# Gated graph neural network over batched node features and an adjacency matrix

A Trainium2 kernel in raw Bass, and a series of changes to it. Each change is traced through the code, then its result is given.

The kernel takes the batches in groups of four, two slots of two batches each, and runs a normalised input layer followed by STEPS = 5 gated update steps per slot. Each round after the first two, which use direct products, multiplies by the adjacency matrix through seven block products, K_A0 to K_S4, on fp16 high and low parts; the products accumulate in the PSUM banks ps_a, ps_b and ps_c. The scalar engine copies banks into m_sum, rounds values to fp16 and evaluates the sigmoid and tanh, the vector engine forms remainders, sums and the new state, gpsimd computes moments, and the sync queue issues the transposing DMAs. Nothing is scheduled automatically: counting semaphores order all engines, and prod_done rises by KS = 7 per round, so a wait names a product by its position in the order of issue.

## The inputs

The reference program's inputs, by name, type and shape:

~~~text
x: float32 [16, 1024, 128]
adj: float32 [1024, 1024]
L0_gnn_weight: float32 [128, 128]
L0_gnn_bias: float32 [128]
L1_gnn_w3_w: float32 [128, 256]
L1_gnn_w3_b: float32 [128]
L1_gnn_u3_w: float32 [128, 128]
L1_gnn_u3_b: float32 [128]
L1_gnn_w4_w: float32 [128, 256]
L1_gnn_w4_b: float32 [128]
L1_gnn_w5_w: float32 [128, 256]
L1_gnn_w5_b: float32 [128]
L1_gnn_u5_w: float32 [128, 128]
L1_gnn_u5_b: float32 [128]
~~~

## The kernel

This version passes the check below. Parts that the changes do not touch are left out, as marked.

~~~python
import concourse.bass as bass
from concourse import mybir
from contextlib import ExitStack
def gnn_kernel(nc, x, adj, w0, b0, w3, b3, u3, c3, w4, b4, w5, b5, u5, c5, out):
    F32 = mybir.dt.float32
    F16 = mybir.dt.float16
    I32 = mybir.dt.int32
    ACT = mybir.ActivationFunctionType
    ALU = mybir.AluOpType
    BATCHES, NODES, D = x.shape
    P = 128
    BLOCKS = NODES // P
    HALF = NODES // 2
    HB = BLOCKS // 2
    GROUPS = BATCHES // 4
    STEPS = 5
    END = STEPS - 1
    ROUNDS = 2 + 2 * STEPS
    EPS = 1e-5
    K_A0, K_S1, K_S2, K_A1, K_S3, K_B1, K_S4 = range(7)
    KS = 7
    STEP_ORDER = (K_A0, K_S1, K_S2, K_A1, K_S3, K_B1, K_S4)
    LAYER_ORDER = (K_A0, K_S1, K_S2, K_S3, K_A1, K_B1, K_S4)
    FIRST_ORDER = (K_A0, K_A1, K_S1, K_S2, K_S3, K_B1, K_S4)
    K_Y12 = KS
    DIRECT = ((0, K_A0, K_A1), (2, K_A0, K_A1), (3, K_Y12, K_S4), (1, K_Y12, K_S4))
    DIRECT_RANK = {0: 0, 2: 1, 3: 2, 1: 3}
    PLACE = {K_A0: 0, K_A1: 1, K_B1: 3, K_S2: 4, K_S4: 5, K_S3: 6, K_S1: 7}
    QUARTERS = (0, 3, 2, 1)
    POS = {0: 0, 3: 1, 2: 2, 1: 3}
    SIDES = (slice(0, 4, 3), slice(1, 3))
    SCALE16 = 1024.0
    TOP_EXP = 12
    M_SCALE = 2.0 ** -21
    M_EXP = 10 - 21
    EXP_UNIT = float(1 << 23)
    LEAST_EXP = 37.0
    NEWTON_STEPS = 3
    MOMENT_OPS = 6 + 4 * NEWTON_STEPS
    OPENING_OPS = 5 + 3 * NEWTON_STEPS
    RSQRT_GUESS = float(0x5F3759DF)
# ... lines 42 to 45 left out
    with ctx:
        def sb(name, shape, dt=F32):
            return ctx.enter_context(nc.sbuf_tensor(name, shape, dt))
        def two(name, shape, dt=F32):
            return [sb(f"{name}_{s}", shape, dt) for s in range(2)]
        def bank(name):
            return ctx.enter_context(nc.psum_tensor(name, [P, HALF], F32))
        def sem(name):
            return ctx.enter_context(nc.semaphore(name))
# ... lines 55 to 74 left out
        GATES, CAND = range(2)
# ... lines 76 to 81 left out
        BZ, BR, BV = range(3)
# ... lines 83 to 91 left out
        nx_hi = sb("nx_hi", [P, 8, HB, D], F16)
        nx_lo = sb("nx_lo", [P, 8, HB, D], F16)
        ny_hi = sb("ny_hi", [P, 8, HB, D], F16)
        ny_lo = sb("ny_lo", [P, 8, HB, D], F16)
        n16_hi = [s16_hi.rearrange("p q (b d) -> p q b d", b=HB), ny_hi]
        n16_lo = [s16_lo.rearrange("p q (b d) -> p q b d", b=HB), ny_lo]
        END_PLACE = ((0, 1, 2, 3), (0, 4, 2, 7))
        END_PARTS = ((slice(0, 2), slice(2, 4)), (slice(0, 8, 4), slice(2, 8, 5)))
        xr = [sb(f"xr{k}", [P, 2 * BLOCKS, D])[:, :, :] for k in range(3)]
        xr.append(area[:, 3, :, :].rearrange("p q n -> p (q n)").rearrange("p (b d) -> p b d", d=D))
        ysc = sb("ysc", [P, 2 * BLOCKS, D])
        m_hi = sb("m_hi", [P, 4, HALF], F16)
        m_lo = sb("m_lo", [P, 4, HALF], F16)
# ... lines 105 to 123 left out
        U_BANK = {0: ps_u[0], 3: ps_u[1], 2: ps_u[2], 1: ps_u[0]}
        V_BANK = {0: ps_v[0], 3: ps_v[1], 2: ps_v[0], 1: ps_v[1]}
        L_BANK = {0: ps_v[0], 3: ps_v[1], 2: ps_u[0], 1: ps_u[1]}
        END_BANK = {0: ps_u[0], 3: ps_u[1], 2: ps_u[2], 1: ps_a}
        ps_adj = ps_u + ps_v
        P_BANK = {K_A0: ps_a, K_S1: ps_c, K_S2: ps_a, K_A1: ps_b, K_S3: ps_a, K_B1: ps_a, K_S4: ps_c}
        OPENS = (K_A0, K_S1, K_A1)
# ... lines 131 to 165 left out
        l0_done = sem("l0_done")
        end_done = sem("end_done")
        minus_done = sem("minus_done")
        last_hi_in = [sem(f"last_hi_in{q}") for q in range(4)]
        last_lo_in = [sem(f"last_lo_in{q}") for q in range(4)]
        last_part_done = sem("last_part_done")
        kept_done = sem("kept_done")
        moved_done = sem("moved_done")
        last_h_done = sem("last_h_done")
        evac_done = sem("evac_done")
        m_hi_done = sem("m_hi_done")
        h16_hi_done = sem("h16_hi_done")
        s16_hi_done = sem("s16_hi_done")
        r_ready = sem("r_ready")
# ... lines 180 to 214 left out
        T_ROWS = {K_A0: A11, K_A1: A12, K_Y12: A21, K_S4: A22, K_S1: A11, K_S2: t2_rows, K_S3: A21, K_B1: A12}
        T_ORDER = (K_A0, K_A1, K_Y12, K_S4, K_S1, K_S2, K_S3, K_B1)
        def t_block(half, k):
            return y12[half] if k == K_Y12 else (t_hi, t_lo)[half][:, k, :, :]
        T_RANK = {k: n for n, k in enumerate(T_ORDER)}
        T_SUMMED = {K_S1: 1, K_S2: 2, K_S3: 3, K_B1: 4}
# ... lines 221 to 233 left out
        def final(p):
            return p == GROUPS - 1
        def layer_before(p, t, slot):
# ... lines 237 to 240 left out
            return None
        def n_step(p, t, slot):
            return 2 * STEPS * p + 2 * t + slot
        def n_sum(p, t, slot):
            return 2 * END * p + 2 * t + slot
        def n_layer(p, slot):
            return 2 * p + slot
        def in_ny(p, slot):
            return slot == (0 if p > 0 else 1)
        def g_step(p, t, slot):
            return ROUNDS * p + 2 + 2 * t + slot + (slot + 1 if t == END and not final(p) else 0)
        def g_layer(p, slot):
            return slot if p == 0 else ROUNDS * (p - 1) + 10 + 2 * slot
        def made(g, k, order=STEP_ORDER):
            return KS * g + order.index(k) + 1
        def made_direct(g, q):
            return KS * (g + 1) if DIRECT_RANK[q] == 3 else KS * g + DIRECT_RANK[q] + 1
        def step_of(s):
            p, rest = divmod(s, 2 * STEPS)
            return p, rest // 2, rest % 2
        def order_of(p, t, slot):
            return FIRST_ORDER if p == 0 and t == 0 and slot == 0 else STEP_ORDER
        def sums_made(s):
            p, t, slot = step_of(s)
            return n_sum(p, t, slot) + 1 if t < END else 2 * END * (p + 1)
        def steps_ahead(p, t, slot, dt, to_slot):
            return t == dt and slot == to_slot and not final(p)
        def moments(e, p, layer, slot):
# ... lines 269 to 282 left out
            wait_apart(2)
            e.tensor_scalar(g[:, :], g[:, :], 0.25, None, ALU.mult).then_inc(op, 1)
            e.wait_ge(op, c + 3)
            e.tensor_tensor(v[:, :], v[:, :], g[:, :], op=ALU.add).then_inc(op, 1)
            wait_apart(4)
            e.tensor_scalar(r[:, :].bitcast(I32), v[:, :].bitcast(I32), -0.5, RSQRT_GUESS, ALU.mult, ALU.add)
            e.tensor_scalar(g[:, :], v[:, :], 0.5, None, ALU.mult).then_inc(op, 1)
            for k in range(NEWTON_STEPS):
                last_by = SCALE16 if k == NEWTON_STEPS - 1 else 1.0
# ... lines 292 to 331 left out
        def n_place_free(e, p, layer, slot, part):
            ks = ((K_A0, K_A1), (K_B1,), (K_S1, K_S2), (K_S3, K_S4))[part]
            if layer == 0 and slot == 1 and p > 0:
                e.wait_ge(prod_done, max(made(g_layer(p, 0), k, LAYER_ORDER) for k in ks))
            elif layer == 0 and p > 1:
                e.wait_ge(prod_done, KS * (g_step(p - 1, 0, 0) + 1))
                e.wait_ge(out_ready, 4 * (p - 1))
            elif layer == 0 and p > 0:
                e.wait_ge(prod_done, KS * (g_step(0, 0, 1) + 1))
                for k in range(2):
                    e.wait_ge(first_in[1][k], 4 * 16)
            elif layer == 1 and slot == 0 and p > 0:
                e.wait_ge(prod_done, max(made(g_layer(p, 1), k, LAYER_ORDER) for k in ks))
            elif layer == 1 and slot == 1 and p > 0:
                e.wait_ge(prod_done, max(made(g_step(p - 1, END, 1), k) for k in ks))
            elif layer == 1 and slot == 1:
                e.wait_ge(prod_done, KS * (g_layer(0, 1) + 1))
        block = ctx.enter_context(nc.Block())
        @block.sync
        def _(sp):
            def batches(p, slot):
                return slice(4 * p + 2 * slot, 4 * p + 2 * slot + 2)
            def load_x(p, slot):
                n = n_layer(p, slot)
                if n == 3:
                    sp.wait_ge(t_lo_done, (KS + 1) * HB)
                if n >= 4:
                    sp.wait_ge(stored[n % 4], 16 * (n // 4))
                sp.dma_start(xr[n % 4].rearrange("p (n b) d -> p n (b d)", n=2),
                             x_dram[:, batches(p, slot), :]).then_inc(x_loaded[n % 4], 16)
            def store(p, slot):
                n = n_layer(p, slot)
                sp.wait_ge(out_ready, 2 * n + 2)
                sp.dma_start(out_dram[:, batches(p, slot), :],
                             xr[n % 4].rearrange("p (n b) d -> p n (b d)", n=2)
                             ).then_inc(stored[n % 4], 16)
            def turn(p, t, slot, g):
                s, e = n_step(p, t, slot), n_sum(p, t, slot)
                if t == 0 and slot == 0:
                    for k in range(2):
                        sp.wait_ge(first_in[1][k], 4 * 16 * (p + 1))
                for k, hi_done, hi, lo_done, lo in (
                        (K_A0, (h16_hi_done, 2 * s + 1), h16_hi[slot][:, 0, :],
                         (h16_lo_done, 2 * s + 1), h16_lo[slot][:, 0, :]),
                        (K_S1, (s16_hi_done, 2 * e + 1), s16_hi[:, 0, :], (s16_lo_done, 2 * e + 1), s16_lo[:, 0, :]),
                        (K_S2, (s16_hi_done, 2 * e + 1), s16_hi[:, 1, :], (s16_lo_done, 2 * e + 1), s16_lo[:, 1, :]),
                        (K_A1, (h16_hi_done, 2 * s + 2), h16_hi[slot][:, 1, :],
                         (h16_lo_done, 2 * s + 2), h16_lo[slot][:, 1, :]),
                        (K_S3, (s16_hi_done, 2 * e + 2), s16_hi[:, 2, :], (s16_lo_done, 2 * e + 2), s16_lo[:, 2, :]),
                        (K_B1, (h16_hi_done, 2 * s + 1), h16_hi[slot][:, 3, :],
                         (h16_lo_done, 2 * s + 1), h16_lo[slot][:, 3, :]),
                        (K_S4, (s16_hi_done, 2 * e + 2), s16_hi[:, 3, :], (s16_lo_done, 2 * e + 2), s16_lo[:, 3, :])):
                    sp.wait_ge(prod_done, made(g, k))
                    sp.wait_ge(*hi_done)
                    sp.dma_start_transpose(nx_hi[:, PLACE[k], :, :], hi).then_inc(turned_hi[k], 16)
                    sp.wait_ge(*lo_done)
                    sp.dma_start_transpose(nx_lo[:, PLACE[k], :, :], lo).then_inc(turned_lo[k], 16)
            def turn_end(p, slot):
                s = n_step(p, END, slot)
                if slot == 0:
                    for k in (K_S1, K_S2, K_S3, K_S4):
                        sp.wait_ge(turned_hi[k], 16 * 2 * END * (p + 1))
                        sp.wait_ge(turned_lo[k], 16 * 2 * END * (p + 1))
                else:
                    for k in range(2):
                        sp.wait_ge(first_in[0][k], 4 * 16 * (p + 2))
                for q in QUARTERS:
                    done, place = 2 * s + 1 + POS[q] // 2, END_PLACE[slot][q]
                    if slot == 1 and q != 2:
                        sp.wait_ge(prod_done, made(g_step(p + 1, 0, 0), {0: K_A0, 3: K_S1, 1: K_S2}[q]))
                    sp.wait_ge(h16_hi_done, done)
                    sp.dma_start_transpose(n16_hi[slot][:, place, :, :], h16_hi[slot][:, q, :]
                                           ).then_inc(last_hi_in[q] if final(p) else end_hi_in[q // 2], 16)
                    sp.wait_ge(h16_lo_done, done)
                    sp.dma_start_transpose(n16_lo[slot][:, place, :, :], h16_lo[slot][:, q, :]
                                           ).then_inc(last_lo_in[q] if final(p) else end_lo_in[q // 2], 16)
            def turn_first(p, slot):
                n = n_layer(p, slot)
                if p > 0:
                    for k in range(2):
                        sp.wait_ge(end_hi_in[k], 2 * 16 * (n - 1))
                        sp.wait_ge(end_lo_in[k], 2 * 16 * (n - 1))
                for q in range(4):
                    for done, source, dest in ((n_hi_done[1], ny_hi if in_ny(p, slot) else nx_hi, h16_hi[slot]),
                                               (n_lo_done[1], ny_lo if in_ny(p, slot) else nx_lo, h16_lo[slot])):
                        sp.wait_ge(done, 4 * n + 1 + q // 2)
                        sp.dma_start_transpose(dest[:, q, :].rearrange("p (b n) -> p b n", b=HB),
                                               flat(source[:, q, :, :])).then_inc(first_in[slot][q // 2], 16)
            load_x(0, 0)
            for b in range(BLOCKS):
                sp.dma_start(adj_in[:, b, :], adj_dram[b, :, :]).then_inc(adj_in_done[b], 16)
            load_x(0, 1)
            def layer(p, slot):
# ... lines 425 to 428 left out
            def step(p, t, slot):
# ... lines 430 to 443 left out
                        turn_end(p, 0)
                    else:
                        turn_first(p + 1, 0)
                elif t == END:
                    turn(p, t - 1, 1, g)
                elif slot == 1:
                    turn(p, t, 0, g)
                elif t > 0:
                    turn(p, t - 1, 1, g)
            all_rounds(layer, step)
            n = n_layer(GROUPS - 1, 0)
            for k, batch in enumerate((1, 0)):
                sp.wait_ge(out_ready, 2 * n + 1 + k)
                sp.dma_start(out_dram[:, BATCHES - 4 + batch, :], xr[n % 4][:, BLOCKS * batch:BLOCKS * (batch + 1), :
                                                                            ].rearrange("p b d -> p (b d)")
                             ).then_inc(stored[n % 4], 16)
            n = n_layer(GROUPS - 1, 1)
            for q in QUARTERS:
                sp.wait_ge(out_ready, 2 * n + 1 + POS[q])
                sp.dma_start(out_dram[:, BATCHES - 2 + q // 2, (q % 2) * HB * D:(q % 2 + 1) * HB * D],
                             flat(quarter(xr[n % 4], q))).then_inc(stored[n % 4], 16)
            for k in range(4):
                sp.wait_ge(stored[k], 16 * (GROUPS // 2 + {n % 4: 3, (n - 1) % 4: 1}.get(k, 0)))
        @block.gpsimd
        def _(pool):
            pool.memset(ones[:, :], 1.0)
            pool.memset(ident[:, :], 0.0).then_inc(ident_done, 1)
            pool.wait_ge(ident_done, 1)
            pool.affine_select(out=ident[:, :], in_=ident[:, :], compare_op=ALU.not_equal, fill=1.0, base=0,
                               pattern=[[-1, P]], channel_multiplier=1).then_inc(ident_done, 1)
            def scale_weights():
                pool.wait_ge(top_ready, 1)
                pool.wait_ge(w_maxed, 1)
                nc.gpsimd.tensor_scalar(w_max[:, 3:5], w_max[:, 3:5], 1.0 / SCALE16, None, ALU.mult)
                nc.gpsimd.tensor_scalar(w_max[:, 0:3], w_max[:, 0:3], m_inv[:, :], 1.0, ALU.mult, ALU.mult
                                        ).then_inc(w_op, 1)
                pool.wait_ge(w_op, 1)
                nc.gpsimd.tensor_scalar(w_max[:, 1:2], w_max[:, 1:2], w_max[:, 0:1], None, ALU.max)
                nc.gpsimd.tensor_scalar(w_max[:, 2:3], w_max[:, 2:3], w_max[:, 4:5], None, ALU.max
# ... lines 483 to 499 left out
            def bias_x(p, slot):
                n = n_layer(p, slot)
                pool.wait_ge(b0_in, 16)
                pool.wait_ge(y_ready[0], 4 * n + 4)
                pool.dma_start(xr[n % 4], b0_rows[:, :].unsqueeze(1).to_broadcast([P, 2 * BLOCKS, D]),
                               accum_op=ALU.add).then_inc(x_biased[slot], 16)
            def normalise_late(slot):
                n = n_layer(0, slot)
                pool.wait_ge(moment_op[1], MOMENT_OPS * (n + 1))
                pool.wait_ge(n_lo_done[slot], 8 - 4 * slot)
                for b in range(2 * HB, 4 * HB):
                    last = nc.gpsimd.tensor_scalar(ysc[:, b, :], xr[n][:, b, :], rstd[slot][:, b:b + 1],
                                                   shift[slot][:, b:b + 1], ALU.mult, ALU.add)
                last.then_inc(y_late_op, 1)
                pool.wait_ge(y_late_op, slot + 1)
                nc.gpsimd.tensor_scalar(ysc[:, 2 * HB:4 * HB, :], ysc[:, 2 * HB:4 * HB, :], 0.0, None, ALU.max
                                        ).then_inc(y_late_done, 1)
# ... lines 517 to 521 left out
            for slot in range(2):
                normalise_late(slot)
            pool.wait_ge(top_spread, 1)
            nc.gpsimd.tensor_scalar(minus_ident, ident[:, :], -1.0, None, ALU.mult).then_inc(minus_done, 1)
            for p in range(1, GROUPS):
                for slot in range(2):
                    moments(pool, p, 0, slot)
                for slot in range(2):
                    bias_x(p, slot)
                for slot in range(2):
                    moments(pool, p, 1, slot)
        @block.tensor
        def _(pe):
            pe.wait_ge(ident_done, 2)
            def transpose_rows(k, js=range(HB)):
                for j in js:
                    unit = HB * T_RANK[k] + j
                    if k in T_SUMMED:
                        pe.wait_ge(t_sum_done, T_SUMMED[k])
                    else:
                        pe.wait_ge(adj_in_done[j + (HB if k in (K_Y12, K_S4) else 0)], 16)
                    if unit >= len(ps_adj):
                        pe.wait_ge(t_hi_done, unit - len(ps_adj) + 1)
# ... lines 545 to 549 left out
            def transpose_weights():
                pe.wait_ge(w_scaled, 1)
                pe.wait_ge(t_lo_done, HB * (T_RANK[K_S1] + 1))
                pe.wait_ge(m_lo_done, 3)
                for k in range(1, 6):
# ... lines 555 to 557 left out
            def block_product(k, a_hi, a_lo, js=range(HB)):
# ... lines 559 to 564 left out
                if js[-1] == HB - 1:
                    last.then_inc(prod_done, 1)
            def bank_free(g, k):
                if g == 2 and k in (K_A0, K_A1):
                    pe.wait_ge(m_lo_done, 4 * g - (1 if k == K_A0 else 0))
                elif k == K_A0 and g > 0:
                    pe.wait_ge(m_lo_done, 4 * (g - 1) + 1 + POS[2])
                elif k == K_S1 and g > 0:
                    pe.wait_ge(c_done, 3 * g)
                elif k == K_S2:
                    pe.wait_ge(evac_done, 3 * g + 1)
                elif k == K_S3:
                    pe.wait_ge(evac_done, 3 * g + 2)
                elif k == K_B1:
# ... lines 579 to 581 left out
            def direct_product(g, q):
# ... lines 583 to 588 left out
                for half, k in enumerate(DIRECT[DIRECT_RANK[q]][1:]):
# ... lines 590 to 593 left out
                    for j in range(HB):
                        for n, (a, b) in enumerate(((ny_hi, 0), (ny_hi, 1), (ny_lo, 0))):
                            last = nc.tensor.matmul(o[:, :], a[:, 4 * g + q - q % 2 + half, j, :],
                                                    t_block(b, k)[:, j, :], start=(half == 0 and j == 0 and n == 0),
                                                    stop=(half == 1 and j == HB - 1 and n == 2))
                last.then_inc(prod_done, KS - 3 if DIRECT_RANK[q] == 3 else 1)
            def split_count(n, k):
                return 4 * n + {K_A0: 1, K_A1: 1, K_B1: 2, K_S1: 3, K_S2: 3, K_S3: 4, K_S4: 4}[k]
# ... lines 602 to 616 left out
            def step_product(p, t, slot, k):
                bank_free(g_step(p, t, slot), k)
                if p == 0 and t == 0 and slot == 0:
                    pe.wait_ge(t_hi_done, HB * (T_RANK[k] + 1))
                    pe.wait_ge(t_lo_done, HB * (T_RANK[k] + 1))
                if t == 0:
                    n = n_layer(p, slot)
                    pe.wait_ge(n_hi_done[1], split_count(n, k))
                    pe.wait_ge(n_lo_done[1], split_count(n, k))
                else:
                    e = n_sum(p, t - 1, slot)
                    pe.wait_ge(turned_hi[k], 16 * (e + 1))
                    pe.wait_ge(turned_lo[k], 16 * (e + 1))
                if t == 0 and in_ny(p, slot):
                    block_product(k, ny_hi, ny_lo)
                else:
                    block_product(k, nx_hi, nx_lo)
# ... lines 634 to 667 left out
            def layer(p, slot):
# ... lines 669 to 685 left out
                elif p == 0:
# ... lines 687 to 689 left out
                    pe.wait_ge(t_hi_done, HB * (T_RANK[K_S2] + 1))
                    pe.wait_ge(t_lo_done, HB * (T_RANK[K_S2] + 1))
                    for q in QUARTERS:
                        layer_out(0, 0, q)
# ... lines 694 to 709 left out
            def step(p, t, slot):
# ... lines 711 to 715 left out
                else:
                    if s > 0:
                        pe.wait_ge(cand_ready, 4 * s)
                        pe.wait_ge(z_ready, 4 * s)
                    for q in QUARTERS[3:] if p == 0 and t == 0 else QUARTERS:
                        layer_out(*before, q)
                if order_of(p, t, slot) == FIRST_ORDER:
                    step_product(p, t, slot, K_A1)
                    step_product(p, t, slot, K_S1)
                    step_product(p, t, slot, K_S2)
                else:
                    step_product(p, t, slot, K_S1)
                    step_product(p, t, slot, K_S2)
                    step_product(p, t, slot, K_A1)
                step_product(p, t, slot, K_S3)
                if t == 0:
# ... lines 732 to 737 left out
                if s > 0:
                    pe.wait_ge(z_ready, 4 * s)
                u_product(slot, 0)
                u_product(slot, 3)
# ... lines 742 to 748 left out
                z_product(s, 3)
                pe.wait_ge(z_ready, 4 * s + 1)
                u_product(slot, 1)
                r_product(g, 1)
# ... lines 753 to 757 left out
            s = n_step(GROUPS - 1, END, 1)
            v_product(s, 2)
            v_product(s, 1)
            pe.wait_ge(z_ready, 4 * s + 4)
            pe.wait_ge(minus_done, 1)
            def turn_kept(q):
                pe.wait_ge(kept_done, POS[q] + 1)
                for k in range(HB):
                    c = slice(k * P, (k + 1) * P)
                    nc.tensor.matmul(END_BANK[q][:, c], h[1][:, q, c], minus_ident, start=(k == 0), stop=True,
                                     skip_group_check=(k > 0))
            def turn_moved(q):
                pe.wait_ge(moved_done, POS[q] + 1)
                for k in range(HB):
# ... lines 772 to 774 left out
                last.then_inc(end_done, 1)
            def turn_state(q):
                pe.wait_ge(last_h_done, POS[q] + 1)
                for k in range(HB):
                    c = slice(k * P, (k + 1) * P)
                    last = nc.tensor.transpose(END_BANK[q][:, c], cand[:, q, c], ident[:, :])
                last.then_inc(end_done, 1)
            turn_state(0)
            turn_kept(2)
            turn_state(3)
            turn_kept(1)
            turn_moved(2)
            turn_moved(1)
        @block.scalar
        def _(act):
            act.dma_start(w_raw[:, L0, :], w0).then_inc(w0_in, 16)
            nc.scalar.preload_act_table(ACT.Sigmoid)
            act.wait_ge(adj_in_done[HB - 1], 16)
# ... lines 793 to 824 left out
            def normalise(p, layer, slot, quarters=range(4)):
                n = n_layer(p, slot)
                act.wait_ge(moment_op[layer], MOMENT_OPS * (n + 1))
                if quarters[0] == 0:
                    ysc_free(p, layer, slot)
                source = xr[n % 4]
                for q in quarters:
                    for b in range(HB * q, HB * (q + 1)):
                        last = nc.scalar.activation(ysc[:, b, :], source[:, b, :], ACT.Relu,
                                                    bias=shift[slot][:, b:b + 1], scale=rstd[slot][:, b:b + 1])
                    last.then_inc(y_ready[layer], 3 if p == 0 and layer == 1 and q == 1 else 1)
            def round_n(p, layer, slot, part):
                n, dest = n_layer(p, slot), nx_hi if layer == 1 and not in_ny(p, slot) else ny_hi
                rows4 = ysc[:, :, :].rearrange("p (q b) d -> p q (b d)", q=4)
                dest8 = dest[:, :, :, :].rearrange("p k b d -> p k (b d)")
                if part < 2:
                    act.wait_ge(y_ready[layer], 4 * n + 2 * part + 2)
                else:
                    act.wait_ge(n_sum_done[layer], 4 * n + part + 1)
                if p == 0 and layer == 1 and part == 1:
                    act.wait_ge(y_late_done, slot + 1)
                n_place_free(act, p, layer, slot, part)
                at = ((slice(0, 2), slice(0, 2)), (slice(3, 4), slice(3, 4)) if layer == 0 else
                      (slice(2, 4), slice(2, 4)), (slice(0, 4, 3), slice(4, 8, 3)), (slice(1, 3), slice(5, 7)))[part]
                if layer == 0 and p == 0:
                    at = (slice(2 * part, 2 * part + 2), slice(4 * slot + 2 * part, 4 * slot + 2 * part + 2))
                nc.scalar.activation(dest8[:, at[1], :], rows4[:, at[0], :], ACT.Copy
                                     ).then_inc(n_hi_done[layer], 2 if layer == 0 and p == 0 else 1)
            def round_h(s, slot, side):
                act.wait_ge(h_ready, 2 * s + side + 1)
                nc.scalar.activation(h16_hi[slot][:, SIDES[side], :], h[slot][:, SIDES[side], :], ACT.Copy
                                     ).then_inc(h16_hi_done, 1)
            def round_s(p, t, slot, part):
                e = n_sum(p, t, slot)
                act.wait_ge(s_done, 4 * e + 2 * part + 2)
                for k in ((K_S1, K_S2), (K_S3, K_S4))[part]:
                    if e > 0:
                        act.wait_ge(turned_hi[k], 16 * e)
                if p > 0 and t == 0 and slot == 0:
                    act.wait_ge(out_ready, 4 * p - 2)
                nc.scalar.activation(s16_hi[:, 2 * part:2 * part + 2, :], state_sum[:, 2 * part:2 * part + 2, :],
                                     ACT.Copy).then_inc(s16_hi_done, 1)
            def evacuate(g, s, n, order=STEP_ORDER):
                k, q = ((K_A0, 0), (K_S2, 1), (K_S3, 3))[n]
                act.wait_ge(prod_done, made(g, k, order))
                if s > 0:
                    act.wait_ge(h_ready, 2 * (s - 1) + 1 + POS[q] // 2)
                if g > 2:
                    act.wait_ge(m_lo_done, 4 * (g - 1) + POS[q] + 1)
                nc.scalar.activation(m_sum[:, q, :], ps_a[:, :], ACT.Copy).then_inc(evac_done, 1)
            def round_m(g, q, order=STEP_ORDER):
                if g < 2:
                    if g == 1:
                        act.wait_ge(l0_done, POS[q] + 1)
                    act.wait_ge(prod_done, made_direct(g, q))
                    source = direct_bank(g, q)[:, :]
                elif q == 2:
                    act.wait_ge(prod_done, made(g, K_B1, order))
                    source = ps_a[:, :]
                else:
                    act.wait_ge(c_done, 3 * g + {0: 1, 3: 2, 1: 3}[q])
                    source = m_sum[:, q, :]
                nc.scalar.activation(m_hi[:, q, :], source, ACT.Copy, scale=M_SCALE).then_inc(m_hi_done, 1)
            def candidate(s, q):
                act.wait_ge(v_done, 4 * s + POS[q] + 1)
                nc.scalar.activation(cand[:, q, :], V_BANK[q][:, :], ACT.Tanh,
                                     bias=bias[:, BV:BV + 1], scale=w_inv[:, CAND:CAND + 1]).then_inc(cand_ready, 1)
# ... lines 892 to 895 left out
            def sigmoid_z(s, q):
# ... lines 897 to 900 left out
                nc.scalar.activation(z[:, q, :], U_BANK[q][:, :], ACT.Sigmoid, bias=bias[:, BZ:BZ + 1],
                                     scale=w_inv[:, GATES:GATES + 1]).then_inc(z_ready, 1)
            def round_rh(s, q):
                act.wait_ge(rh_done, 4 * s + POS[q] + 1)
                nc.scalar.activation(rh_hi[:, q, :], rh[:, q, :], ACT.Copy).then_inc(rh_hi_done, 1)
            def layer(p, slot):
# ... lines 907 to 928 left out
                    act.wait_ge(bias_done, 1)
                elif p == 0:
                    round_m(g, 0)
                    round_m(g, 2)
                    round_rows(K_S3)
                    normalise(0, 1, 0, range(2))
                    round_n(0, 1, 0, 0)
                    round_m(g, 3)
                    round_rows(K_B1)
                    round_n(0, 1, 0, 1)
                    round_m(g, 1)
                    round_n(0, 1, 0, 2)
                else:
                    t, other = (END, 0) if slot == 1 else (END - 1, 1)
                    s = n_step(p - 1, t, other)
                    candidate(s, 3)
# ... lines 945 to 967 left out
            def step(p, t, slot):
                g, s, before = g_step(p, t, slot), n_step(p, t, slot), layer_before(p, t, slot)
                first0, first1 = t == 0 and slot == 0, t == 0 and slot == 1
                if before is None:
# ... lines 972 to 979 left out
                    if first0:
                        normalise(p, 1, 1, range(2))
                    if first1:
                        round_n(p, 1, 1, 3)
                    candidate(s - 1, 2)
                    candidate(s - 1, 1)
                    evacuate(g, s, 0)
                    round_h(s - 1, 1 - slot, 0)
                    if steps_ahead(p, t, slot, 2, 1):
                        normalise(p + 1, 0, 0, range(1, 2))
                    if steps_ahead(p, t, slot, 3, 0):
                        normalise(p + 1, 0, 0, range(3, 4))
                    if first0:
                        normalise(p, 1, 1, range(2, 3))
                    round_h(s - 1, 1 - slot, 1)
                    evacuate(g, s, 1)
                    if sums:
                        round_s(before_p, before_t, 1 - slot, 0)
                        round_s(before_p, before_t, 1 - slot, 1)
                    if first0:
                        round_n(p, 1, 1, 0)
                        normalise(p, 1, 1, range(3, 4))
                        round_n(p, 1, 1, 1)
                else:
                    if t == 0:
                        round_n(p, 1, 0, 3)
                    if t == END and slot == 0:
                        normalise(p + 1, 0, 1, range(2, 4))
                    if t == END and slot == 1:
                        round_n(p + 1, 1, 0, 0)
                        normalise(p + 1, 1, 0, range(2, 4))
                    evacuate(g, s, 0, order_of(p, t, slot))
                    if t == END and slot == 0:
                        round_n(p + 1, 0, 1, 0)
                        round_n(p + 1, 0, 1, 1)
                    if t == END and slot == 1:
                        round_n(p + 1, 1, 0, 1)
                    evacuate(g, s, 1, order_of(p, t, slot))
# ... lines 1018 to 1066 left out
        def _(dve):
# ... lines 1068 to 1172 left out
            def rest_n(p, layer, slot, part):
                n, hi, lo = n_layer(p, slot), *((nx_hi, nx_lo) if layer == 1 and not in_ny(p, slot) else (ny_hi, ny_lo))
                rows4 = ysc[:, :, :].rearrange("p (q b) d -> p q (b d)", q=4)
                hi8 = hi[:, :, :, :].rearrange("p k b d -> p k (b d)")
                lo8 = lo[:, :, :, :].rearrange("p k b d -> p k (b d)")
                dve.wait_ge(n_hi_done[layer], 4 * n + (2 * part + 2 if layer == 0 and p == 0 else part + 1))
                n_place_free(dve, p, layer, slot, part)
                at = ((slice(0, 2), slice(0, 2)), (slice(3, 4), slice(3, 4)) if layer == 0 else
                      (slice(2, 4), slice(2, 4)), (slice(0, 4, 3), slice(4, 8, 3)), (slice(1, 3), slice(5, 7)))[part]
                if layer == 0 and p == 0:
                    at = (slice(2 * part, 2 * part + 2), slice(4 * slot + 2 * part, 4 * slot + 2 * part + 2))
                nc.vector.tensor_sub(lo8[:, at[1], :], rows4[:, at[0], :], hi8[:, at[1], :]
                                     ).then_inc(n_lo_done[layer], 2 if layer == 0 and p == 0 else 1)
# ... lines 1186 to 1199 left out
            def first_h(p, slot, parts=range(2)):
                for k in parts:
                    part = (slice(None), slice(2 * k, 2 * k + 2), slice(None))
                    dve.wait_ge(first_in[slot][k], 4 * 16 * (p + 1))
                    nc.vector.tensor_add(h[slot][part], h16_hi[slot][part], h16_lo[slot][part]
                                         ).then_inc(h_first_done, 1)
# ... lines 1206 to 1217 left out
            def new_state(s, slot, side):
                part = (slice(None), SIDES[side], slice(None))
                dve.wait_ge(cand_ready, 4 * s + 2 * side + 2)
                nc.vector.scalar_tensor_tensor(out=cand[part], in0=cand[part], scalar=SCALE16, in1=h[slot][part],
                                               op0=ALU.mult, op1=ALU.subtract).then_inc(diff_done, 1)
                dve.wait_ge(z_ready, 4 * s + 2 * side + 2)
                dve.wait_ge(diff_done, 2 * s + side + 1)
                nc.vector.tensor_mul(cand[part], cand[part], z[part]).then_inc(zdiff_done, 1)
                dve.wait_ge(zdiff_done, 2 * s + side + 1)
                nc.vector.tensor_add(h[slot][part], h[slot][part], cand[part]).then_inc(h_ready, 1)
# ... lines 1228 to 1245 left out
            def rest_s(e, part):
                two_of = (slice(None), slice(2 * part, 2 * part + 2), slice(None))
                dve.wait_ge(s16_hi_done, 2 * e + part + 1)
                for k in ((K_S1, K_S2), (K_S3, K_S4))[part]:
                    if e > 0:
                        dve.wait_ge(turned_lo[k], 16 * e)
                nc.vector.tensor_sub(s16_lo[two_of], state_sum[two_of], s16_hi[two_of]).then_inc(s16_lo_done, 1)
            def times_h(s, slot, q):
                dve.wait_ge(r_ready, 4 * s + POS[q] + 1)
                nc.vector.tensor_mul(rh[:, q, :], rh[:, q, :], h[slot][:, q, :]).then_inc(rh_done, 1)
            def rest_rh(s, q):
                dve.wait_ge(rh_hi_done, 4 * s + POS[q] + 1)
                nc.vector.tensor_sub(rh_lo[:, q, :], rh[:, q, :], rh_hi[:, q, :]).then_inc(rh_lo_done, 1)
# ... lines 1259 to 1267 left out
            def last_output(q, high, second):
                n = n_layer(GROUPS - 1, 0)
                x1 = quarter(xr[n % 4], q)
                dve.wait_ge((last_hi_in if high else last_lo_in)[q], 16)
                if second:
                    dve.wait_ge(last_part_done, POS[q] + 1)
                op = nc.vector.scalar_tensor_tensor(
                    out=x1, in0=(n16_hi if high else n16_lo)[0][:, END_PLACE[0][q], :, :], scalar=1.0 / SCALE16,
                    in1=x1, op0=ALU.mult, op1=ALU.add)
                if not second:
                    op.then_inc(last_part_done, 1)
                elif q in (1, 2):
                    op.then_inc(out_ready, 1)
            def keep(s, q):
                dve.wait_ge(z_ready, 4 * s + POS[q] + 1)
                nc.vector.scalar_tensor_tensor(out=h[1][:, q, :], in0=z[:, q, :], scalar=1.0, in1=h[1][:, q, :],
                                               op0=ALU.subtract, op1=ALU.mult).then_inc(kept_done, 1)
            def move(s, q):
                dve.wait_ge(cand_ready, 4 * s + POS[q] + 1)
                nc.vector.scalar_tensor_tensor(out=cand[:, q, :], in0=cand[:, q, :], scalar=SCALE16, in1=z[:, q, :],
                                               op0=ALU.mult, op1=ALU.mult).then_inc(moved_done, 1)
            def last_h(q):
                dve.wait_ge(kept_done, POS[q] + 1)
                dve.wait_ge(moved_done, POS[q] + 1)
                nc.vector.tensor_sub(cand[:, q, :], cand[:, q, :], h[1][:, q, :]).then_inc(last_h_done, 1)
# ... lines 1293 to 1362 left out
            def step(p, t, slot):
                g, s, before = g_step(p, t, slot), n_step(p, t, slot), layer_before(p, t, slot)
                other, first0, first1 = 1 - slot, t == 0 and slot == 0, t == 0 and slot == 1
                if before is None:
                    before_t = t if slot == 1 else (t - 1) % STEPS
                    before_p = p if s % (2 * STEPS) > 0 else p - 1
                    sums = before_t < END
                    e = n_sum(before_p, before_t, other)
                    new_state(s - 1, other, 0)
                    if first1:
                        first_h(p, 1, range(1, 2))
                    new_state(s - 1, other, 1)
                    if first1:
                        rest_n(p, 1, 1, 3)
                    if sums:
                        sum_state(e, s - 1, other, 0)
                    rest_h16(s - 1, other, 0)
# ... lines 1380 to 1419 left out
                if first0 and p == 0:
                    rest_m(g, 0)
                if first0 and p > 0:
                    first_h(p, 0, range(1, 2))
                if last:
                    last_output(2, True, False)
                if sums and not first1:
                    rest_s(e, 1)
                rest_m(g, 3)
                if sums and first1:
                    rest_s(e, 1)
                if first0 and p == 0:
                    first_h(0, 0)
                if last:
                    last_output(2, False, True)
                if steps_ahead(p, t, slot, END, 0):
                    sum_n(p + 1, 0, 1, [0])
# ... lines 1437 to 1461 left out
                    rest_n(p + 1, 0, 0, 0)
                if steps_ahead(p, t, slot, 3, 1):
                    sum_n(p + 1, 0, 0, [1])
                times_h(s, slot, 2)
                if last:
                    last_output(1, False, True)
                    keep(s, 0)
                if first0:
                    sum_n(p, 1, 1, [1])
                if steps_ahead(p, t, slot, END, 1):
                    rest_n(p + 1, 1, 0, 2)
                times_h(s, slot, 1)
                rest_rh(s, 2)
                if last:
                    keep(s, 3)
                rest_rh(s, 1)
                if last:
                    keep(s, 2)
                if first0:
                    rest_n(p, 1, 1, 2)
                    first_h(p, 1, range(1))
                if steps_ahead(p, t, slot, END, 1):
                    rest_n(p + 1, 1, 0, 3)
                if steps_ahead(p, t, slot, 1, 1):
                    statistics0(p + 1, 0)
                if steps_ahead(p, t, slot, 2, 1):
                    statistics0(p + 1, 1)
# ... lines 1489 to 1499 left out
            all_rounds(layer, step)
            s, n = n_step(GROUPS - 1, END, 1), n_layer(GROUPS - 1, 1)
            move(s, 0)
            last_h(0)
            keep(s, 1)
            move(s, 3)
            last_h(3)
            move(s, 2)
            move(s, 1)
            for q in QUARTERS:
                dve.wait_ge(end_done, POS[q] + 1)
                x1 = flat(quarter(xr[n % 4], q))
                nc.vector.scalar_tensor_tensor(out=x1, in0=END_BANK[q][:, :], scalar=1.0 / SCALE16, in1=x1,
                                               op0=ALU.mult, op1=ALU.add).then_inc(out_ready, 1)
_INS = ["x", "adj", "L0_gnn_weight", "L0_gnn_bias", "L1_gnn_w3_w", "L1_gnn_w3_b", "L1_gnn_u3_w", "L1_gnn_u3_b",
        "L1_gnn_w4_w", "L1_gnn_w4_b", "L1_gnn_w5_w", "L1_gnn_w5_b", "L1_gnn_u5_w", "L1_gnn_u5_b"]
def kernel(**inputs):
# ... lines 1517 to 1522 left out
    for name in _INS:
        a = _np.ascontiguousarray(inputs[name])
        arrays[f"in_{name}_dram"] = a
        args.append(nc.dram_tensor(f"in_{name}_dram", a.shape, _mybir.dt.from_np(a.dtype), kind="ExternalInput").ap())
    shape = inputs["x"].shape
    args.append(nc.dram_tensor("out_0_dram", shape, _mybir.dt.float32, kind="ExternalOutput").ap())
# ... lines 1529 to 1532 left out
~~~

## The check

Each version is built for the chip and then run in the instruction-level simulator with its race detector on. The run must end, and the outputs must be finite and agree with the reference within bounds. A version can fail by a data race (a PSUM bank conflict among them), a semaphore race, a deadlock, NaN or inf, wrong values, a read of memory that it has not written, or a refusal by the build. The simulator fills memory that was never written with NaN and refuses most reads of bytes that still belong to an earlier tile.

## Change 1, to the kernel above

This one passes the check and is taken as given; some later changes start from it.

~~~diff
--- before.py
+++ after.py
@@ -259,7 +259,7 @@
             p, rest = divmod(s, 2 * STEPS)
             return p, rest // 2, rest % 2
         def order_of(p, t, slot):
-            return FIRST_ORDER if p == 0 and t == 0 and slot == 0 else STEP_ORDER
+            return FIRST_ORDER if t == 0 else STEP_ORDER
         def sums_made(s):
             p, t, slot = step_of(s)
             return n_sum(p, t, slot) + 1 if t < END else 2 * END * (p + 1)
@@ -365,7 +365,7 @@
                 sp.dma_start(out_dram[:, batches(p, slot), :],
                              xr[n % 4].rearrange("p (n b) d -> p n (b d)", n=2)
                              ).then_inc(stored[n % 4], 16)
-            def turn(p, t, slot, g):
+            def turn(p, t, slot, g, order=STEP_ORDER):
                 s, e = n_step(p, t, slot), n_sum(p, t, slot)
                 if t == 0 and slot == 0:
                     for k in range(2):
@@ -381,7 +381,7 @@
                         (K_B1, (h16_hi_done, 2 * s + 1), h16_hi[slot][:, 3, :],
                          (h16_lo_done, 2 * s + 1), h16_lo[slot][:, 3, :]),
                         (K_S4, (s16_hi_done, 2 * e + 2), s16_hi[:, 3, :], (s16_lo_done, 2 * e + 2), s16_lo[:, 3, :])):
-                    sp.wait_ge(prod_done, made(g, k))
+                    sp.wait_ge(prod_done, made(g, k, order))
                     sp.wait_ge(*hi_done)
                     sp.dma_start_transpose(nx_hi[:, PLACE[k], :, :], hi).then_inc(turned_hi[k], 16)
                     sp.wait_ge(*lo_done)
@@ -398,7 +398,8 @@
                 for q in QUARTERS:
                     done, place = 2 * s + 1 + POS[q] // 2, END_PLACE[slot][q]
                     if slot == 1 and q != 2:
-                        sp.wait_ge(prod_done, made(g_step(p + 1, 0, 0), {0: K_A0, 3: K_S1, 1: K_S2}[q]))
+                        sp.wait_ge(prod_done, made(g_step(p + 1, 0, 0), {0: K_A0, 3: K_S1, 1: K_S2}[q],
+                                                    FIRST_ORDER))
                     sp.wait_ge(h16_hi_done, done)
                     sp.dma_start_transpose(n16_hi[slot][:, place, :, :], h16_hi[slot][:, q, :]
                                            ).then_inc(last_hi_in[q] if final(p) else end_hi_in[q // 2], 16)
@@ -447,7 +448,7 @@
                 elif t == END:
                     turn(p, t - 1, 1, g)
                 elif slot == 1:
-                    turn(p, t, 0, g)
+                    turn(p, t, 0, g, order_of(p, t, slot))
                 elif t > 0:
                     turn(p, t - 1, 1, g)
             all_rounds(layer, step)
@@ -569,7 +570,7 @@
                     pe.wait_ge(m_lo_done, 4 * g - (1 if k == K_A0 else 0))
                 elif k == K_A0 and g > 0:
                     pe.wait_ge(m_lo_done, 4 * (g - 1) + 1 + POS[2])
-                elif k == K_S1 and g > 0:
+                elif k in (K_S1, K_A1) and g > 0:
                     pe.wait_ge(c_done, 3 * g)
                 elif k == K_S2:
                     pe.wait_ge(evac_done, 3 * g + 1)
@@ -992,7 +993,7 @@
                     if first0:
                         normalise(p, 1, 1, range(2, 3))
                     round_h(s - 1, 1 - slot, 1)
-                    evacuate(g, s, 1)
+                    evacuate(g, s, 1, order_of(p, t, slot))
                     if sums:
                         round_s(before_p, before_t, 1 - slot, 0)
                         round_s(before_p, before_t, 1 - slot, 1)
@@ -1369,8 +1370,6 @@
                     sums = before_t < END
                     e = n_sum(before_p, before_t, other)
                     new_state(s - 1, other, 0)
-                    if first1:
-                        first_h(p, 1, range(1, 2))
                     new_state(s - 1, other, 1)
                     if first1:
                         rest_n(p, 1, 1, 3)
@@ -1423,11 +1422,9 @@
                     first_h(p, 0, range(1, 2))
                 if last:
                     last_output(2, True, False)
-                if sums and not first1:
+                if sums:
                     rest_s(e, 1)
                 rest_m(g, 3)
-                if sums and first1:
-                    rest_s(e, 1)
                 if first0 and p == 0:
                     first_h(0, 0)
                 if last:
@@ -1479,7 +1476,7 @@
                     keep(s, 2)
                 if first0:
                     rest_n(p, 1, 1, 2)
-                    first_h(p, 1, range(1))
+                    first_h(p, 1)
                 if steps_ahead(p, t, slot, END, 1):
                     rest_n(p + 1, 1, 0, 3)
                 if steps_ahead(p, t, slot, 1, 1):
~~~

## Change 2, to the kernel above

~~~diff
--- before.py
+++ after.py
@@ -95,6 +95,7 @@
         ny_lo = sb("ny_lo", [P, 8, HB, D], F16)
         n16_hi = [s16_hi.rearrange("p q (b d) -> p q b d", b=HB), ny_hi]
         n16_lo = [s16_lo.rearrange("p q (b d) -> p q b d", b=HB), ny_lo]
+        z_less = ny_hi[:, :, :, :].rearrange("p k b d -> p (k b d)").bitcast(F32).rearrange("p (q n) -> p q n", q=4)
         END_PLACE = ((0, 1, 2, 3), (0, 4, 2, 7))
         END_PARTS = ((slice(0, 2), slice(2, 4)), (slice(0, 8, 4), slice(2, 8, 5)))
         xr = [sb(f"xr{k}", [P, 2 * BLOCKS, D])[:, :, :] for k in range(3)]
@@ -169,7 +170,9 @@
         last_hi_in = [sem(f"last_hi_in{q}") for q in range(4)]
         last_lo_in = [sem(f"last_lo_in{q}") for q in range(4)]
         last_part_done = sem("last_part_done")
+        less_done = sem("less_done")
         kept_done = sem("kept_done")
+        kept_last = sem("kept_last")
         moved_done = sem("moved_done")
         last_h_done = sem("last_h_done")
         evac_done = sem("evac_done")
@@ -530,6 +533,14 @@
                     bias_x(p, slot)
                 for slot in range(2):
                     moments(pool, p, 1, slot)
+            s = n_step(GROUPS - 1, END, 1)
+            for k, q in enumerate(QUARTERS[:3]):
+                pool.wait_ge(z_ready, 4 * s + POS[q] + 1)
+                nc.gpsimd.tensor_scalar(z_less[:, q, :], z[:, q, :], 1.0, None, ALU.subtract).then_inc(less_done, 1)
+                pool.wait_ge(less_done, k + 1)
+                pool.wait_ge(rh_done, 4 * s + POS[q] + 1)
+                nc.gpsimd.tensor_tensor(h[1][:, q, :], h[1][:, q, :], z_less[:, q, :], op=ALU.mult
+                                        ).then_inc(kept_done, 1)
         @block.tensor
         def _(pe):
             pe.wait_ge(ident_done, 2)
@@ -761,7 +772,7 @@
             pe.wait_ge(z_ready, 4 * s + 4)
             pe.wait_ge(minus_done, 1)
             def turn_kept(q):
-                pe.wait_ge(kept_done, POS[q] + 1)
+                pe.wait_ge(kept_last, 1)
                 for k in range(HB):
                     c = slice(k * P, (k + 1) * P)
                     nc.tensor.matmul(END_BANK[q][:, c], h[1][:, q, c], minus_ident, start=(k == 0), stop=True,
@@ -1465,18 +1476,13 @@
                 times_h(s, slot, 2)
                 if last:
                     last_output(1, False, True)
-                    keep(s, 0)
                 if first0:
                     sum_n(p, 1, 1, [1])
                 if steps_ahead(p, t, slot, END, 1):
                     rest_n(p + 1, 1, 0, 2)
                 times_h(s, slot, 1)
                 rest_rh(s, 2)
-                if last:
-                    keep(s, 3)
                 rest_rh(s, 1)
-                if last:
-                    keep(s, 2)
                 if first0:
                     rest_n(p, 1, 1, 2)
                     first_h(p, 1, range(1))
@@ -1503,8 +1509,9 @@
             last_h(0)
             keep(s, 1)
             move(s, 3)
+            move(s, 2)
             last_h(3)
-            move(s, 2)
+            last_h(2)
             move(s, 1)
             for q in QUARTERS:
                 dve.wait_ge(end_done, POS[q] + 1)
~~~

The change moves three of the last step's keep operations to gpsimd through z_less, a view of ny_hi, makes turn_kept wait on kept_last, and adds last_h(2). Two things are to be checked: whether kept_last reaches 1 once the h[1] quarters that turn_kept reads are scaled, and whether quarter 2's kept term is subtracted exactly once across last_h(2), turn_kept(2) and turn_moved(2).

The diff declares `kept_last` and awaits it in `turn_kept`, while `keep` still ends in `.then_inc(kept_done, 1)` and the gpsimd loop posts kept_done too. kept_last stays at 0, so the tensor engine stops at `turn_kept(2)`. For quarter 2, `last_h(2)` subtracts h[1] from cand, and `turn_kept(2)` also puts h[1] times minus_ident into its END_BANK: the term counts twice.

A third fault is met before both. kept_done now has two sources: gpsimd for quarters 0, 3 and 2, and the vector engine's `keep(s, 1)`. `last_h(0)` waits for 1, which only gpsimd can supply, since `keep(s, 1)` comes after it. `last_h(3)` then waits for POS[3] + 1 = 2. After gpsimd's quarter 0, the second count may come from its quarter 3 or from `keep(s, 1)`, and no line orders those two. In the latter case `last_h(3)` can read h[1] quarter 3 before gpsimd has scaled it.

`last_h(3)` needs nothing from `turn_kept`, so this ambiguous wait is reached while the tensor engine stands; the double subtraction lies behind the blocked `turn_kept(2)`.

Verdict: it fails with a semaphore race.

Result: the version failed with a semaphore race.

~~~text
SemaphoreRace: DVE (I-18432) waits for semaphore $176 kept_done >= 2, which can be met by Pool (I-2271) (incremented it to 2) and also by Pool (I-2271) (incremented it to 2), Pool (I-2276) (incremented it to 4): on hardware the wait may pass after either.
~~~

## Change 3, on top of change 1

~~~diff
--- before.py
+++ after.py
@@ -993,7 +993,7 @@
                     if first0:
                         normalise(p, 1, 1, range(2, 3))
                     round_h(s - 1, 1 - slot, 1)
-                    evacuate(g, s, 1, order_of(p, t, slot))
+                    evacuate(g, s, 1)
                     if sums:
                         round_s(before_p, before_t, 1 - slot, 0)
                         round_s(before_p, before_t, 1 - slot, 1)
~~~

The change makes the K_S2 evacuation in the step branch without a preceding layer count prod_done by the default STEP_ORDER instead of order_of(p, t, slot). Two things are to be checked: whether in a t == 0 step that count is reached only after K_S2's last matmul into ps_a, and whether evac_done at 3 * g + 2 lets K_S3 into ps_a only after m_sum holds K_S2's finished sum.

In a t == 0 step the tensor engine issues K_A0, K_A1, K_S1, K_S2, and each adds one to prod_done. For p == 0 and slot == 1, `g_step` gives g = 3, so their counts are 22, 23, 24 and 25. `evacuate(g, s, 1)` has k = K_S2 and now the default STEP_ORDER, index 2, so it waits for 7 * 3 + 3 = 24. That is K_S1's count, and K_S1 writes ps_c. The remaining waits are h_ready >= 2, the previous step's state, and m_lo_done >= 12, round 2's split. None covers K_S2, so the scalar engine can read ps_a while K_S2's matmuls write it. The PSUM page of the Trainium skill calls two engines on one bank and quadrant at once a collision error.

K_S3 waits for evac_done >= 3 * 3 + 2 = 11, which this copy posts. The count shows that the copy ended, not that it began after K_S2. m_sum quarter 1 can therefore lack part of K_S2's sum when K_S3 is admitted to ps_a, so the second place fails with the first.

Verdict: it fails with a data race.

Result: the version failed with a data race.

~~~text
PsumBankConflict: PSUM bank conflict (core 0): Activation READ(ps_a) and the earlier PE WRITE(ps_a) both use PSUM bank 0, partitions 0-31, and nothing orders them: the earlier instruction is PE instruction #614 and engine Activation is only synchronized with PE instructions through #602. Two engines may not access one 2048-byte PSUM bank within the same 32-partition quadrant at the same time, reads included and whether or not their bytes overlap (here partitions 0-127 on PE and 0-127 on Activation): the bank is one single-ported RAM per partition and the hardware does not arbitrate. On trn2 the NEFF runs to completion and NRT reports TRAINIUM_NC_ERROR_TYPE_PSUM_COLLISION (NRT_EXEC_COMPLETED_WITH_ERR, code 1004), a colliding read can return corrupted data and a colliding Activation or DVE write is mostly dropped; measured for every pairing of a PE write, an Activation read or write and a DVE read or write in one block, clean across quadrants and across banks. Order the two with a semaphore wait, or put them on different banks. (neuron-cc's scheduler fences such pairs, in a pass concourse does not run; Tile serializes the accesses to each PSUM bank.)
[cut]
~~~

## Change 4, on top of change 1

~~~diff
--- before.py
+++ after.py
@@ -21,7 +21,7 @@
     KS = 7
     STEP_ORDER = (K_A0, K_S1, K_S2, K_A1, K_S3, K_B1, K_S4)
     LAYER_ORDER = (K_A0, K_S1, K_S2, K_S3, K_A1, K_B1, K_S4)
-    FIRST_ORDER = (K_A0, K_A1, K_S1, K_S2, K_S3, K_B1, K_S4)
+    FIRST_ORDER = (K_A0, K_A1, K_S2, K_S1, K_S3, K_B1, K_S4)
     K_Y12 = KS
     DIRECT = ((0, K_A0, K_A1), (2, K_A0, K_A1), (3, K_Y12, K_S4), (1, K_Y12, K_S4))
     DIRECT_RANK = {0: 0, 2: 1, 3: 2, 1: 3}
@@ -722,8 +722,8 @@
                         layer_out(*before, q)
                 if order_of(p, t, slot) == FIRST_ORDER:
                     step_product(p, t, slot, K_A1)
+                    step_product(p, t, slot, K_S2)
                     step_product(p, t, slot, K_S1)
-                    step_product(p, t, slot, K_S2)
                 else:
                     step_product(p, t, slot, K_S1)
                     step_product(p, t, slot, K_S2)
@@ -984,7 +984,7 @@
                         round_n(p, 1, 1, 3)
                     candidate(s - 1, 2)
                     candidate(s - 1, 1)
-                    evacuate(g, s, 0)
+                    evacuate(g, s, 0, order_of(p, t, slot))
                     round_h(s - 1, 1 - slot, 0)
                     if steps_ahead(p, t, slot, 2, 1):
                         normalise(p + 1, 0, 0, range(1, 2))
~~~

The change swaps K_S1 and K_S2 in FIRST_ORDER and in the tensor engine's t == 0 issue sequence, and passes order_of to the K_A0 evacuation. Two things are to be checked: whether every prod_done wait for K_S1 or K_S2 in a t == 0 step counts by the swapped order, and whether K_S2's earlier evac_done wait on ps_a is met without depending on K_S1.

With the new tuple K_S2 has index 2 and K_S1 index 3, so their prod_done counts are 7 * g + 3 and 7 * g + 4; the other five keep theirs. The tensor engine's t == 0 branch now issues K_A1, K_S2, K_S1, in step with the tuple. `turn` receives `order_of`, `turn_end` passes `FIRST_ORDER` for K_S1 and K_S2, and `evacuate(g, s, 1, order_of(p, t, slot))` waits for 7 * g + 3, K_S2's own count. The added argument on `evacuate(g, s, 0, ...)` leaves K_A0 at 7 * g + 1. These waits read the one tuple, so they move together.

K_S2 enters ps_a after evac_done >= 3 * g + 1, posted by the K_A0 evacuation. That copy waits for prod_done 7 * g + 1, for h_ready of step s - 1, and for m_lo_done of round g - 1. K_S1 of round g is in none of these, and it writes ps_c. Both products share the operand count 4 * n + 3, and group 0's layer branch already waits for K_S2's turned rows. K_S1 follows with its own `c_done` wait, so no circle forms.

Verdict: it passes the check.

Result: the version passed the check.

## Change 5, to the kernel above

~~~diff
--- before.py
+++ after.py
@@ -932,9 +932,10 @@
                     round_m(g, 2)
                     round_rows(K_S3)
                     normalise(0, 1, 0, range(2))
+                    round_m(g, 3)
                     round_n(0, 1, 0, 0)
-                    round_m(g, 3)
                     round_rows(K_B1)
+                    normalise(0, 1, 0, range(2, 4))
                     round_n(0, 1, 0, 1)
                     round_m(g, 1)
                     round_n(0, 1, 0, 2)
@@ -999,7 +1000,6 @@
                     if first0:
                         round_n(p, 1, 1, 0)
                         normalise(p, 1, 1, range(3, 4))
-                        round_n(p, 1, 1, 1)
                 else:
                     if t == 0:
                         round_n(p, 1, 0, 3)
@@ -1008,7 +1008,7 @@
                     if t == END and slot == 1:
                         round_n(p + 1, 1, 0, 0)
                         normalise(p + 1, 1, 0, range(2, 4))
-                    evacuate(g, s, 0, order_of(p, t, slot))
+                    evacuate(g, s, 0)
                     if t == END and slot == 0:
                         round_n(p + 1, 0, 1, 0)
                         round_n(p + 1, 0, 1, 1)
@@ -1369,8 +1369,6 @@
                     sums = before_t < END
                     e = n_sum(before_p, before_t, other)
                     new_state(s - 1, other, 0)
-                    if first1:
-                        first_h(p, 1, range(1, 2))
                     new_state(s - 1, other, 1)
                     if first1:
                         rest_n(p, 1, 1, 3)
@@ -1423,11 +1421,9 @@
                     first_h(p, 0, range(1, 2))
                 if last:
                     last_output(2, True, False)
-                if sums and not first1:
+                if sums:
                     rest_s(e, 1)
                 rest_m(g, 3)
-                if sums and first1:
-                    rest_s(e, 1)
                 if first0 and p == 0:
                     first_h(0, 0)
                 if last:
@@ -1479,7 +1475,7 @@
                     keep(s, 2)
                 if first0:
                     rest_n(p, 1, 1, 2)
-                    first_h(p, 1, range(1))
+                    first_h(p, 1)
                 if steps_ahead(p, t, slot, END, 1):
                     rest_n(p + 1, 1, 0, 3)
                 if steps_ahead(p, t, slot, 1, 1):
~~~

The change reorders scalar-engine work in group 0's layer, adds a normalise of quarters 2 and 3, drops round_n(p, 1, 1, 1), and regroups first_h and rest_s. Two things are to be checked: whether n_hi_done[1] still reaches each count awaited for slot 1's parts, and whether ysc quarters 2 and 3 have one writer beside normalise_late, with y_ready[1] counts still matching round_n's waits.

In layer 1 each `round_n` call adds one to n_hi_done[1], and `rest_n` waits for `4 * n + part + 1`, so each n needs four calls. The diff deletes `round_n(p, 1, 1, 1)` from the first0 branch. Slot 1 of that group gets three, and `rest_n(p, 1, 1, 3)` waits for 4 * n + 4, one more than arrives. That would hang, but it lies in a step, after group 0's layer rounds.

In that layer `normalise(0, 1, 0, range(2))` posts 1 and then 3 to y_ready[1], four in all, the 3 also standing in for quarters 2 and 3. Those are written by gpsimd: `normalise_late(0)` fills ysc blocks 2 * HB to 4 * HB. The added `normalise(0, 1, 0, range(2, 4))` writes the same blocks from the scalar engine. It waits only for moment_op[1] >= 18, a count gpsimd also awaits, and skips `ysc_free` because quarters[0] is 2. The `y_late_done` wait sits in `round_n(0, 1, 0, 1)`, issued afterwards. Nothing orders the two writers. y_ready[1] also reaches 6, already slot 1's part 0 count.

Verdict: it fails with a data race.

Result: the version failed with a data race.

~~~text
RaceCondition: Single-core race (core 0)
WRITE(ysc) without proper synchronization with prior op WRITE(ysc) which is Pool instruction #70, but this WRITE is only synchronized with Pool instructions through #68.
Prior Instruction I-1668 :  PL TensorScalarPtr wait:S[n_lo_done0]>=8 out=[dt.float32@ysc_set+1024:[[2048, 128], [1, 128]]] in=[dt.float32@xr0_set+1024:[[2048, 128], [1, 128]], dt.float32@rstd_0_set+8:[[16, 128], [1, 1]], dt.float32@shift_0_set+8:[[16, 128], [1, 1]]] op0=AluOpType.mult reverse0=False op1=AluOpType.add reverse1=False apply_transpose=False is_tensor_scalar_addr=False is_scalar_tensor_tensor=False is_tensor_tensor_scan=False negate_second_output=False 
[cut]
~~~
